# A change to a kernel

A Trainium2 kernel in Tile for eight cores. Each change is traced through the code before it is run; then its result is given, and at the end why.

## The inputs

From the reference program:

~~~python
kernel_name = 'mk_adaln_d1_jaxref_r4_396dff'
~~~

The reference program's inputs, by name, type and shape, before any split over the cores:

~~~text
L0_attn_x: bfloat16 [4, 1024, 256]
L0_attn_Wq: bfloat16 [256, 256]
L0_attn_bq: bfloat16 [256]
L0_attn_Wk: bfloat16 [256, 256]
L0_attn_bk: bfloat16 [256]
L0_attn_Wv: bfloat16 [256, 256]
L0_attn_bv: bfloat16 [256]
L0_attn_Wo: bfloat16 [256, 256]
L0_attn_bo: bfloat16 [256]
L0_ffn_wf: bfloat16 [256, 256]
L0_ffn_uf: bfloat16 [256, 256]
L0_ffn_bf: bfloat16 [256]
L0_ffn_wi: bfloat16 [256, 256]
L0_ffn_ui: bfloat16 [256, 256]
L0_ffn_bi: bfloat16 [256]
L0_ffn_wc: bfloat16 [256, 256]
L0_ffn_uc: bfloat16 [256, 256]
L0_ffn_bc: bfloat16 [256]
L0_ffn_wo: bfloat16 [256, 256]
L0_ffn_uo: bfloat16 [256, 256]
L0_ffn_bo: bfloat16 [256]
L0_ffn_in_c: bfloat16 [256]
L0_c: bfloat16 [4, 256]
L0_wmod: bfloat16 [256, 1536]
~~~

## The kernel

This version passes the check below.

~~~python
from concourse import mybir
import concourse.bass as bass
from concourse.masks import make_identity
F32 = mybir.dt.float32
BF = mybir.dt.bfloat16
ACT = mybir.ActivationFunctionType
ALU = mybir.AluOpType
AX = mybir.AxisListType
ET = mybir.EngineType
GROUPS = [list(range(8))]
EPS = 1e-5
SHIFT = 1.7 / 12.8
R_MIN, R_MAX = 1e-30, 1e28
ENGS = {ET.PE, ET.Activation, ET.DVE, ET.SP, ET.Pool}
def input_shard_spec():
    ab = ("core_a", "core_b")
    return {
        "L0_attn_x": (ab, None, None),
        "L0_c": (ab, None),
        "L0_attn_Wq": ("hbm", None),
        "L0_attn_Wk": ("hbm", None),
        "L0_attn_Wv": ("hbm", None),
        "L0_attn_bq": ("hbm",),
        "L0_attn_bv": ("hbm",),
    }
def flat(ap):
    n = len(ap.shape)
    names = " ".join("abcdef"[: n - 1])
    return ap.rearrange(f"p {names} -> p ({names})")
def kernel(tc, ins, outs):
    nc = tc.nc
    with (
        tc.sbuf_pool(name="const", bufs=1) as cp,
        tc.sbuf_pool(name="stage", bufs=2) as stp,
        tc.sbuf_pool(name="probs", bufs=4) as pp,
        tc.sbuf_pool(name="ph2", bufs=2) as p2,
        tc.psum_pool(name="psS", bufs=2) as psS,
        tc.psum_pool(name="psA", bufs=2) as psA,
        tc.psum_pool(name="psW", bufs=2) as psW,
    ):
        with tc.manual_schedule(engines=ENGS):
            miss, repeat = body(tc, nc, ins, outs[0], cp, stp, pp, p2, psS, psA, psW)
        redo = nc.values_load(miss[0:1, 0:1], min_val=0, max_val=1)
        with tc.If(redo > 0):
            repeat()
def body(tc, nc, ins, out, cp, stp, pp, p2, psS, psA, psW):
    x_d = ins["L0_attn_x"]
    row = lambda nm: ins[nm].rearrange("(o f) -> o f", o=1)
    xt = cp.tile([128, 8, 256], BF, name="xt")
    c_row = cp.tile([1, 256], BF, name="c_row")
    wmod = cp.tile([128, 2, 1536], BF, name="wmod")
    wmod_d = ins["L0_wmod"].rearrange("(k p) f -> p k f", p=128)
    wraw = {nm: cp.tile([128, 256], BF, name=f"{nm}_raw") for nm in ("Wk", "Wq", "Wv")}
    bq_row = cp.tile([1, 2, 4, 32], BF, name="bq_row")
    bvp = cp.tile([128, 128], BF, name="bvp")
    nc.vector.memset(bq_row[:], 0.0)
    def load_x(t, n):
        nc.sync.dma_start(out=xt[:, t : t + n, :], in_=x_d[0, 128 * t : 128 * (t + n), :].rearrange("(t p) f -> p t f", p=128))
    load_x(0, 2)
    nc.scalar.dma_start(out=c_row[:], in_=ins["L0_c"][:, :])
    load_x(2, 2)
    nc.scalar.dma_start(out=wmod[:, :, 0:512], in_=wmod_d[:, :, 0:512])
    nc.sync.dma_start(out=wraw["Wk"][:], in_=ins["L0_attn_Wk"][:, :])
    nc.sync.dma_start(out=wraw["Wq"][:], in_=ins["L0_attn_Wq"][:, :])
    nc.sync.dma_start(out=wraw["Wv"][:], in_=ins["L0_attn_Wv"][:, :])
    nc.sync.dma_start(
        out=bq_row[:, :, :, 0:16],
        in_=ins["L0_attn_bq"].rearrange("(o g j i) -> o g j i", o=1, g=2, j=4),
    )
    load_x(4, 4)
    nc.sync.dma_start(out=bvp[:], in_=row("L0_attn_bv").broadcast_to([128, 128]))
    xs2 = cp.tile([64, 2, 8, 256], BF, name="xs2")
    nc.sync.dma_start(out=xs2[:], in_=x_d[0, :, :].rearrange("(i s p) f -> p i s f", i=2, s=8))
    nc.sync.dma_start(out=wmod[:, :, 512:1536], in_=wmod_d[:, :, 512:1536])
    wo_a = cp.tile([128, 2, 256], BF, name="wo_a")
    nc.sync.dma_start(out=wo_a[:], in_=ins["L0_attn_Wo"].rearrange("(c p) f -> p c f", p=128))
    boB = cp.tile([4, 256], BF, name="boB")
    nc.sync.dma_start(out=boB[:], in_=row("L0_attn_bo").broadcast_to([4, 256]))
    wf_raw = {}
    for nm in ("wi", "wc", "wf", "wo", "ui", "uc", "uf", "uo"):
        w = cp.tile([128, 2, 256], BF, name=f"{nm}_raw")
        nc.sync.dma_start(out=w[:], in_=ins["L0_ffn_" + nm].rearrange("(c p) f -> p c f", p=128))
        wf_raw[nm] = w
    frow = cp.tile([128, 4, 256], BF, name="frow")
    inc_row = cp.tile([1, 256], BF, name="inc_row")
    ident = cp.tile([128, 128], BF, name="ident")
    make_identity(nc, ident[:])
    mhalf = cp.tile([128, 8], F32, name="mhalf")
    nc.gpsimd.memset(mhalf[:], -0.5)
    ones = cp.tile([128, 128], BF, name="ones")
    nc.vector.memset(ones[:], 1.0)
    wz = cp.tile([128, 512], BF, name="wz")
    nc.vector.memset(wz[:], 0.0)
    selmask = cp.tile([128, 128], BF, name="selmask")
    nc.vector.memset(selmask[:], 0.0)
    kmask = cp.tile([128, 2], F32, name="kmask")
    nc.vector.memset(kmask[:], 0.0)
    for j in range(4):
        nc.vector.memset(selmask[32 * j : 32 * j + 16, 32 * j + 16 : 32 * j + 17], -SHIFT)
        nc.vector.memset(kmask[32 * j : 32 * j + 32, j % 2 : j % 2 + 1], 1.0)
    wT = {nm: cp.tile([128, 2, 2, 4, 32], BF, name=f"{nm}T") for nm in ("Wk", "Wq")}
    nc.vector.memset(wT["Wk"][:], 0.0)
    nc.vector.memset(wT["Wq"][:], 0.0)
    attZ = [cp.tile([128, 1088], BF, name=f"attZ{i}") for i in range(2)]
    for a in attZ:
        nc.vector.memset(a[:], 0.0)
    nc.vector.memset(frow[:], 0.0)
    gpad = cp.tile([128, 2, 256], BF, name="gpad")
    boga = cp.tile([128, 256], BF, name="boga")
    nc.vector.memset(gpad[:], 0.0)
    nc.vector.memset(boga[:], 0.0)
    th = cp.tile([1, 256], F32, name="th")
    nc.scalar.activation(th[:], c_row[:], ACT.Tanh, scale=0.5)
    sil = cp.tile([1, 256], BF, name="sil")
    hc = cp.tile([1, 256], F32, name="hc")
    nc.scalar.activation(hc[:], c_row[:], ACT.Copy, scale=0.5)
    nc.vector.scalar_tensor_tensor(sil[:], th[:], 1.0, hc[:], op0=ALU.add, op1=ALU.mult)
    krow = cp.tile([128, 1], F32, name="krow")
    xn = cp.tile([128, 8, 256], BF, name="xn")
    hT = [cp.tile([128, 1024], BF, name=f"hT{d}") for d in range(2)]
    st = cp.tile([128, 8, 6], F32, name="st")
    mv = cp.tile([128, 8, 2], F32, name="mv")
    rs = cp.tile([128, 8], F32, name="rs")
    modA = cp.tile([128, 4], F32, name="modA")
    def ln_stats(p):
        for t in (2 * p, 2 * p + 1):
            nc.vector.bn_stats(st[:, t, :], xt[:, t, :])
        for t in (2 * p, 2 * p + 1):
            nc.vector.bn_aggr(mv[:, t, :], st[:, t, :])
        r = rs[:, 2 * p : 2 * p + 2]
        nc.vector.tensor_scalar(r, mv[:, 2 * p : 2 * p + 2, 1], EPS, None, op0=ALU.add)
        nc.gpsimd.tensor_tensor(r, r, mhalf[:, 0:2], op=ALU.pow)
    def ln_apply(p, eng=nc.vector):
        for t in (2 * p, 2 * p + 1):
            eng.tensor_scalar(xn[:, t, :], xt[:, t, :], mv[:, t, 0:1], rs[:, t : t + 1], op0=ALU.subtract, op1=ALU.mult)
    def h_transpose(p, pool, tag, act=False):
        if act:
            pts = [pool.tile([128, 2, 128], BF, name=tag)[:] for _ in range(2)]
        else:
            one = pool.tile([128, 2, 2, 128], BF, name=tag)
            pts = [one[:, 0], one[:, 1]]
        for d in range(2):
            for t in range(2):
                nc.tensor.transpose(pts[d][:, t, :], xn[:, 2 * p + t, 128 * d : 128 * d + 128], ident[:])
        for d in range(2):
            pt = pts[d]
            dst = hT[d][:, 256 * p : 256 * p + 256]
            if act and d == 0:
                nc.scalar.activation(dst, flat(pt), ACT.Identity, scale=modA[:, 2 + d : 3 + d], bias=modA[:, d : d + 1])
            else:
                nc.vector.tensor_scalar(dst, flat(pt), modA[:, 2 + d : 3 + d], modA[:, d : d + 1], op0=ALU.mult, op1=ALU.add)
    def warm(n):
        ps = psS.tile([128, 2, 512], F32, name="S")
        for _ in range(n):
            nc.tensor.matmul(ps[:, 0, :], lhsT=ones[:], rhs=wz[:], start=True, stop=True)
    warm(7)
    ps = psA.tile([128, 512], F32, name="acc")
    for k in range(2):
        nc.tensor.matmul(ps[:, k : k + 1], lhsT=sil[0:1, 128 * k : 128 * k + 128], rhs=ones[0:1, 0:1], start=True, stop=True)
    scT = cp.tile([128, 2], BF, name="scT")
    nc.scalar.activation(scT[:], ps[:, 0:2], ACT.Copy)
    warm(2)
    ln_stats(0)
    ln_stats(1)
    nc.vector.reduce_sum(krow[:], ident[:, 16:128:32], axis=AX.X)
    ln_apply(0)
    ln_apply(1)
    ps = psA.tile([128, 512], F32, name="acc")
    for m in range(4):
        for k in range(2):
            nc.tensor.matmul(ps[:, m : m + 1], lhsT=wmod[:, k, 128 * m : 128 * m + 128], rhs=scT[:, k : k + 1], start=(k == 0), stop=(k == 1))
    nc.scalar.activation(modA[:, 0:2], ps[:, 0:2], ACT.Copy)
    nc.scalar.activation(modA[:, 2:4], ps[:, 2:4], ACT.Copy, bias=1.0)
    awk = cp.tile([128, 2, 2, 4, 32], BF, name="awk")
    def turn_w(nm):
        pt = psW.tile([128, 2, 128], BF, name="w")
        for d in range(2):
            nc.tensor.transpose(pt[:, d, :], wraw[nm][:, 128 * d : 128 * d + 128], ident[:])
        src = pt[:].rearrange("p d (g j i) -> p g d j i", g=2, j=4)
        for d in range(2):
            nc.scalar.activation(wT[nm][:, :, d, :, 0:16], src[:, :, d], ACT.Copy)
    turn_w("Wk")
    nc.scalar.activation(awk[:], wT["Wk"][:], ACT.Abs)
    warm(2)
    h_transpose(0, psA, "acc", act=True)
    turn_w("Wq")
    wvT = cp.tile([128, 2, 128], BF, name="wvT")
    pt = psS.tile([128, 2, 128], BF, name="S")
    for d in range(2):
        nc.tensor.transpose(pt[:, d, :], wraw["Wv"][:, 128 * d : 128 * d + 128], ident[:])
    nc.vector.tensor_copy(wvT[:], pt[:])
    warm(1)
    h_transpose(1, psA, "acc", act=True)
    ps = psW.tile([128, 512], F32, name="w")
    for g in range(2):
        nc.tensor.matmul(ps[:, 2 + g : 3 + g], lhsT=bq_row[0:1, g].rearrange("o j i -> o (j i)"), rhs=ones[0:1, 0:1], start=True, stop=True)
    for g in range(2):
        for d in range(2):
            nc.tensor.matmul(ps[:, g : g + 1], lhsT=awk[:, g, d].rearrange("p j i -> p (j i)"), rhs=ones[:, 0:1], start=(d == 0), stop=(d == 1))
    kb = cp.tile([128, 4], F32, name="kb")
    nc.vector.tensor_copy(kb[:], ps[:, 0:4])
    bqc = kb[:, 2:4]
    bq4 = cp.tile([128, 2], F32, name="bq4")
    nc.vector.tensor_scalar(bq4[:], bqc, 0.25, None, op0=ALU.mult)
    sel = cp.tile([128, 2, 128], BF, name="sel")
    for g in range(2):
        nc.vector.tensor_scalar(sel[:, g, :], selmask[:], kb[:, g : g + 1], None, op0=ALU.mult)
    kX = [cp.tile([128, 1024], BF, name=f"kX{g}") for g in range(2)]
    qX = [cp.tile([128, 1024], BF, name=f"qX{g}") for g in range(2)]
    kZ = [cp.tile([128, 1024], BF, name=f"kZ{pr}") for pr in range(4)]
    vaug = cp.tile([128, 8, 8, 17], BF, name="vaug")
    nc.gpsimd.memset(vaug[:, :, :, 16:17], 1.0)
    rowmask = cp.tile([128, 1], F32, name="rowmask")
    def wcol(nm, g, d):
        return wT[nm][:, g, d].rearrange("p j i -> p (j i)")
    def k_proj(g, lh, pool, tag):
        pk = pool.tile([128, 512], F32, name=tag)
        for d in range(2):
            nc.tensor.matmul(pk[:], lhsT=wcol("Wk", g, d), rhs=hT[d][:, 512 * lh : 512 * lh + 512], start=(d == 0), stop=(d == 1))
        return pk
    def k_evac(g, lh, pk):
        nc.vector.tensor_scalar(kX[g][:, 512 * lh : 512 * lh + 512], pk[:], krow[:], None, op0=ALU.add)
    def k_mask(pr, lh, eng=nc.vector):
        sl = slice(512 * lh, 512 * lh + 512)
        eng.tensor_scalar(kZ[pr][:, sl], kX[pr // 2][:, sl], kmask[:, pr % 2 : pr % 2 + 1], None, op0=ALU.mult)
    def q_proj(g, qb, pool, tag, act=False):
        pq = pool.tile([128, 512], F32, name=tag)
        sl = slice(512 * qb, 512 * qb + 512)
        for d in range(2):
            nc.tensor.matmul(pq[:], lhsT=wcol("Wq", g, d), rhs=hT[d][:, sl], start=(d == 0), stop=(d == 1))
        yield 1
        aq = stp.tile([128, 512], BF, name="aq")
        if act:
            nc.scalar.activation(aq[:], pq[:], ACT.Abs, bias=bqc[:, g : g + 1])
        else:
            ab = stp.tile([128, 512], BF, name="aqb")
            nc.vector.tensor_scalar(ab[:], pq[:], bqc[:, g : g + 1], None, op0=ALU.add)
            nc.vector.scalar_tensor_tensor(aq[:], ab[:], -1.0, ab[:], op0=ALU.mult, op1=ALU.max)
        yield 1
        nc.tensor.matmul(pq[:], lhsT=sel[:, g, :], rhs=aq[:], start=False, stop=True, skip_group_check=True)
        if act and g == 0:
            nc.scalar.activation(qX[g][:, sl], pq[:], ACT.Identity, scale=0.25, bias=bq4[:, g : g + 1])
        else:
            nc.vector.tensor_scalar(qX[g][:, sl], pq[:], bqc[:, g : g + 1], 0.25, op0=ALU.add, op1=ALU.mult)
        yield 1
    def v_proj(half, pool, tag):
        pv = pool.tile([128, 4, 128], F32, name=tag)
        for t in range(4):
            kt = 4 * half + t
            for d in range(2):
                nc.tensor.matmul(pv[:, t, :], lhsT=hT[d][:, 128 * kt : 128 * kt + 128], rhs=wvT[:, d, :], start=(d == 0), stop=(d == 1))
        nc.vector.tensor_tensor(
            vaug[:, 4 * half : 4 * half + 4, :, 0:16],
            pv[:].rearrange("p t (h i) -> p t h i", i=16),
            bvp[:].rearrange("p (h i) -> p h i", i=16).unsqueeze(1).broadcast_to([128, 4, 8, 16]), op=ALU.add,
        )
        if half == 0:
            nc.vector.tensor_scalar(vaug[0:1, 0, :, 0:16], vaug[0:1, 0, :, 0:16], 0.5, None, op0=ALU.mult)
    qg = [q_proj(0, 0, psW, "w", act=True), q_proj(1, 0, psW, "w", act=True)]
    next(qg[0])
    pk = k_proj(0, 0, psA, "acc")
    next(qg[0])
    ln_stats(2)
    k_evac(0, 0, pk)
    k_mask(0, 0)
    next(qg[1])
    next(qg[0])
    v_proj(0, psA, "acc")
    next(qg[1])
    ln_apply(2)
    rall = cp.tile([128, 2, 4, 2, 4], F32, name="rall")
    St, Pt = {}, {}
    atn = {}
    accs = {}
    def emit_S(units, u):
        if u >= len(units):
            return
        qb, pr, kt = units[u]
        S = St[u] = psS.tile([128, 2, 512], F32, name="S")
        for hh in range(2):
            sl = slice(64 * hh, 64 * hh + 64)
            nc.tensor.matmul(S[:, hh, :], lhsT=kZ[pr][sl, 128 * kt : 128 * kt + 128], rhs=qX[pr // 2][sl, 512 * qb : 512 * qb + 512], start=True, stop=True)
    def emit_exp(u):
        P = Pt[u] = pp.tile([128, 2, 512], BF, name="P")
        nc.scalar.activation(P[:], St.pop(u)[:], ACT.Exp)
    def opens(units, u, trio):
        qb, pr, kt = units[u]
        return kt == 0 and not (trio and qb == 0 and pr in (1, 2))
    def last(qb, pr):
        return qb == 1 and pr == 3
    def emit_AV(units, u, trio):
        qb, pr, kt = units[u]
        P = Pt.pop(u)
        shared = trio and qb == 0 and pr < 3
        new = opens(units, u, trio)
        if new:
            accs[0 if shared else pr] = [psA.tile([128, 3, 2, 4, 17], F32, name="acc") for _ in range(1 if last(qb, pr) else 2)]
        acc = [a[:, pr if shared else 0] for a in accs[0 if shared else pr]]
        split = 1 if last(qb, pr) else 2
        for hh in range(2):
            h = 4 * (pr // 2) + pr % 2 + 2 * hh
            for qt in range(4):
                for kh in range(split):
                    sl = slice(128 // split * kh, 128 // split * (kh + 1))
                    nc.tensor.matmul(
                        acc[kh][:, hh, qt, :], lhsT=P[sl, hh, 128 * qt : 128 * qt + 128], rhs=vaug[sl, kt, h, :],
                        start=(new and hh == 0 and qt == 0), stop=(kt == 7 and hh == 1 and qt == 3), skip_group_check=True,
                    )
        if kt == 7:
            if pr == 0:
                atn[qb] = p2.tile([128, 4, 128], BF, name="atn")
            if split == 1:
                part = acc[0]
            else:
                both = stp.tile([128, 2, 4, 17], F32, name="part")
                nc.vector.tensor_copy(both[:], acc[1])
                nc.vector.tensor_tensor(both[:], both[:], acc[0], op=ALU.add)
                part = both[:]
            r = rall[:, qb, pr]
            nc.vector.reciprocal(r, part[:, :, :, 16])
            h = 4 * (pr // 2) + pr % 2
            nc.vector.tensor_tensor(
                atn[qb][:].rearrange("p t (h i) -> p h t i", i=16)[:, h : h + 3 : 2], part[:, :, :, 0:16],
                r.unsqueeze(3).broadcast_to([128, 2, 4, 16]), op=ALU.mult,
            )
    def send_att(qb):
        pt = psW.tile([128, 4, 128], BF, name="w")
        for qt in range(4):
            nc.tensor.transpose(pt[:, qt, :], atn[qb][:, qt, :], ident[:])
        attT = p2.tile([128, 512], BF, name="attT")
        nc.vector.tensor_copy(attT[:], flat(pt[:]))
        dst = attZ[qb][:, 64:1088].rearrange("p (r c) -> p r c", c=128)[:, :, 0:64]
        with tc.collective(replica_groups=GROUPS, shared_outs=[dst], sems=1) as cc:
            (sem,) = cc.sems
            inc = cc.remote_dma_broadcast_einops(
                dst, attT[:].rearrange("p (s l) -> p s l", s=8), remote_sem=sem, rearrange="R p S f -> S p R f",
            )
            cc.wait_inc(sem, inc, acquire=[dst])
    scs = cp.tile([128, 8, 2], BF, name="scs")
    scall = cp.tile([128, 8, 2], BF, name="scall")
    nc.gpsimd.tensor_copy(scs[:], scT[:].unsqueeze(1).broadcast_to([128, 8, 2]))
    xr = cp.tile([64, 2, 8, 256], BF, name="xr")
    xrow = cp.tile([128, 2, 2, 256], BF, name="xrow")
    with tc.collective(replica_groups=GROUPS, shared_outs=[xr[:], scall[:]], sems=1) as cc:
        (sem,) = cc.sems
        inc = cc.remote_dma_broadcast_einops(scall[:], scs[:], remote_sem=sem, rearrange="R p S f -> S p R f")
        for i in range(2):
            inc += cc.remote_dma_broadcast_einops(xr[:, i], xs2[:, i], remote_sem=sem, rearrange="R p S f -> S p R f")
        cc.wait_inc(sem, inc, acquire=[xr[:], scall[:]])
    for n, nm in enumerate(("bf", "bi", "bc", "bo")):
        nc.sync.dma_start(out=frow[0:1, n, :], in_=row("L0_ffn_" + nm))
    nc.sync.dma_start(out=inc_row[:], in_=row("L0_ffn_in_c"))
    xr_v = xr[:].rearrange("p i (b bb h) f -> bb h p i b f", b=2, bb=2)
    for bb in range(2):
        for i in range(2):
            nc.sync.dma_start(out=xrow[64 * bb : 64 * bb + 64, i], in_=xr_v[bb, 0][:, i])
    W2, ph = {}, {}
    def projections_rest():
        next(qg[1])
        k_mask(1, 0)
        yield 1
        ln_stats(3)
        yield 1
        p = k_proj(1, 0, psW, "w")
        k_evac(1, 0, p)
        k_mask(2, 0)
        yield 1
        h_transpose(2, psW, "w")
        ln_apply(3)
        yield 1
        yield 1
        h_transpose(3, psW, "w")
        yield 1
        yield 1
        p = k_proj(0, 1, psW, "w")
        k_evac(0, 1, p)
        k_mask(0, 1)
        yield 1
        k_mask(1, 1)
        v_proj(1, psW, "w")
        yield 1
        p = k_proj(1, 1, psW, "w")
        k_evac(1, 1, p)
        k_mask(2, 1)
        yield 1
        k_mask(3, 0)
        k_mask(3, 1)
        yield 1
    def q_rest():
        qs = [q_proj(g, 1, psW, "w") for g in range(2)]
        for order in ((0,), (0, 1), (1,), (), (0,), (1,)):
            for g in order:
                next(qs[g])
                yield 1
    def prep():
        scale = {"wi": 0.5, "wf": 0.5, "ui": 0.25, "uf": 0.25, "uc": 0.5, "uo": 0.5}
        sc4 = scall[:, 0::2, :]
        def turn(nm):
            raw = wo_a if nm == "Wo" else wf_raw[nm]
            pt = psW.tile([128, 2, 2, 128], BF, name="w")
            for i in range(2):
                for o in range(2):
                    nc.tensor.transpose(pt[:, i, o, :], raw[:, o, 128 * i : 128 * i + 128], ident[:])
            w = W2[nm] = cp.tile([128, 2, 256], BF, name=f"{nm}_T")
            nc.vector.tensor_scalar(flat(w[:]), flat(pt[:]), scale.get(nm, 1.0), None, op0=ALU.mult)
            if nm[0] == "u":
                h = W2[nm + "h"] = cp.tile([128, 2, 256], BF, name=f"{nm}_H")
                nc.gpsimd.tensor_scalar(flat(h[:]), flat(w[:]), 0.5, None, op0=ALU.mult)
        def ga_rows(n):
            ps = psW.tile([128, 2, 256], F32, name="w")
            for m in range(2):
                b = 2 * n + m
                nc.tensor.matmul(ps[:, m, :], lhsT=ident[:, b : b + 1].broadcast_to([128, 128]), rhs=gpad[:, 0, :], start=True, stop=True)
            gaB = stp.tile([128, 2, 256], BF, name="gaB")
            nc.vector.tensor_copy(gaB[:], ps[:])
            for m in range(2):
                nc.gpsimd.tensor_tensor(wob[:, 2 * n + m], W2["Wo"][:], gaB[:, m : m + 1, :].broadcast_to([128, 2, 256]), op=ALU.mult)
        turn("Wo")
        yield 1
        ps = psW.tile([4, 2, 256], F32, name="w")
        for n, col in enumerate((512, 1280)):
            for k in range(2):
                nc.tensor.matmul(ps[:, n, :], lhsT=sc4[:, :, k], rhs=wmod[:, k, col : col + 256], start=(k == 0), stop=(k == 1))
        yield 1
        sg = cp.tile([4, 2, 256], F32, name="sg")
        nc.vector.tensor_scalar(sg[:], ps[:], 0.0, -0.5, op0=ALU.is_ge, op1=ALU.add)
        ab = cp.tile([4, 2, 256], F32, name="ab")
        nc.vector.scalar_tensor_tensor(ab[:], sg[:], 4.0, ps[:], op0=ALU.mult, op1=ALU.mult)
        yield 1
        turn("wf")
        nc.vector.scalar_tensor_tensor(gpad[0:4], ab[:], 0.5, sg[:], op0=ALU.max, op1=ALU.mult)
        yield 1
        turn("wi")
        nc.vector.tensor_tensor(boga[0:4], boB[0:4], gpad[0:4, 0, :], op=ALU.mult)
        selb = W2["selb"] = cp.tile([128, 4, 64], BF, name="selb")
        nc.vector.tensor_copy(selb[:], ident[:, 0:4].unsqueeze(2).broadcast_to([128, 4, 64]))
        yield 1
        wob = W2["wob"] = cp.tile([128, 4, 2, 256], BF, name="wob")
        ga_rows(0)
        yield 1
        turn("wc")
        yield 1
        ga_rows(1)
        yield 1
        turn("wo")
        yield 1
        gbB = W2["gbB"] = cp.tile([128, 2, 256], BF, name="gbB")
        ps = psW.tile([128, 2, 256], F32, name="w")
        for b2 in range(2):
            nc.tensor.matmul(ps[:, b2, :], lhsT=selb[:, 2 * b2 : 2 * b2 + 2, :].rearrange("p b l -> p (b l)"), rhs=gpad[:, 1, :], start=True, stop=True)
        nc.vector.tensor_copy(gbB[:], ps[:])
        yield 1
        for nm in ("uf", "ui", "uc", "uo"):
            turn(nm)
            yield 1
        ps = psW.tile([128, 512], F32, name="w")
        for k in range(2):
            nc.tensor.matmul(ps[:, k : k + 1], lhsT=inc_row[0:1, 128 * k : 128 * k + 128], rhs=ones[0:1, 0:1], start=True, stop=True)
        for m in range(4):
            for k in range(2):
                nc.tensor.matmul(ps[:, 8 + 4 * m : 12 + 4 * m], lhsT=wmod[:, k, 768 + 128 * m : 896 + 128 * m], rhs=sc4[:, :, k], start=(k == 0), stop=(k == 1))
        e0 = W2["e0"] = cp.tile([128, 2, 64], BF, name="e0")
        nc.vector.tensor_scalar(e0[:], ps[:, 0:2].unsqueeze(2).broadcast_to([128, 2, 64]), 2.0, None, op0=ALU.mult)
        modB = W2["modB"] = cp.tile([128, 4, 4], F32, name="modB")
        nc.vector.tensor_copy(flat(modB[:])[:, 0:8], ps[:, 8:16])
        nc.vector.tensor_scalar(flat(modB[:])[:, 8:16], ps[:, 16:24], 1.0, None, op0=ALU.add)
        brow = W2["brow"] = cp.tile([128, 3, 256], BF, name="brow")
        nc.vector.tensor_scalar(brow[:, 0:2, :], frow[:, 0:2, :], 0.5, None, op0=ALU.mult)
        nc.vector.tensor_copy(brow[:, 2, :], frow[:, 2, :])
        brow0 = W2["brow0"] = cp.tile([128, 3, 256], BF, name="brow0")
        nc.vector.tensor_copy(brow0[:], brow[:])
        yield 1
        yield 1
        for lo, nms in ((0, ("uf", "ui")), (2, ("uc",))):
            ps = psW.tile([1, 2, 256], F32, name="w")
            for n, nm in enumerate(nms):
                for i in range(2):
                    nc.tensor.matmul(ps[:, n, :], lhsT=e0[:, i, 0:1], rhs=W2[nm][:, i, :], start=(i == 0), stop=(i == 1))
            nn = len(nms)
            nc.vector.tensor_tensor(brow0[0:1, lo : lo + nn, :], ps[:, 0:nn, :], brow[0:1, lo : lo + nn, :], op=ALU.add)
            yield 1
    def bank(kind):
        if kind == "S":
            return psS.tile([128, 2, 512], F32, name="S")[:, 0, :]
        if kind == "A":
            return psA.tile([128, 512], F32, name="acc")[:]
        return psW.tile([128, 512], F32, name="w")[:]
    def rows_in(piece, kind, act=False, slow=False):
        az = attZ[piece]
        st = p2.tile([128, 2, 6], F32, name="st2")
        mv = p2.tile([128, 2, 2], F32, name="mv2")
        rs = [p2.tile([128, 1], F32, name=f"rs2{b2}") for b2 in range(2)]
        x1 = p2.tile([128, 2, 256], F32, name="x1")
        x1n = [p2.tile([128, 256], BF, name=f"x1n{b2}") for b2 in range(2)]
        h2 = [p2.tile([128, 2, 128], BF, name=f"h2{b2}") for b2 in range(2)]
        ph[piece] = (h2, x1)
        ps = [bank(kind)[:, 0:256] for _ in range(2)]
        def own(b2):
            nc.tensor.matmul(ps[b2], lhsT=ident[:], rhs=xrow[:, piece, b2, :], start=True, stop=False, skip_group_check=True)
            nc.tensor.matmul(ps[b2], lhsT=W2["selb"][:, 2 * b2 : 2 * b2 + 2, :].rearrange("p b l -> p (b l)"), rhs=boga[:], start=False, stop=False, skip_group_check=True)
        def attended(b2):
            for bb in range(2):
                for hf in range(2):
                    R = 4 * b2 + 2 * bb + hf
                    o = 128 * R if bb else 128 * R + 64
                    nc.tensor.matmul(ps[b2], lhsT=az[:, o : o + 128], rhs=W2["wob"][:, 2 * b2 + bb, hf, :], start=False, stop=(bb == 1 and hf == 1), skip_group_check=True)
        def stats(b2):
            nc.vector.bn_stats(st[:, b2, :], ps[b2])
            nc.vector.bn_aggr(mv[:, b2, :], st[:, b2, :])
            nc.vector.tensor_scalar(rs[b2][:], mv[:, b2, 1:2], EPS, None, op0=ALU.add)
            nc.gpsimd.tensor_tensor(rs[b2][:], rs[b2][:], mhalf[:, 0:1], op=ALU.pow)
        def normal(b2):
            nc.vector.tensor_scalar(x1n[b2][:], ps[b2], mv[:, b2, 0:1], rs[b2][:], op0=ALU.subtract, op1=ALU.mult)
            if act:
                nc.scalar.activation(x1[:, b2, :], ps[b2], ACT.Copy)
            else:
                nc.vector.tensor_copy(x1[:, b2, :], ps[b2])
        def turn(b2):
            pt = psW.tile([128, 2, 128], BF, name="w")
            for i in range(2):
                nc.tensor.transpose(pt[:, i, :], x1n[b2][:, 128 * i : 128 * i + 128], ident[:])
            return pt
        def modulate(b2, pt):
            for bb in range(2):
                b = 2 * b2 + bb
                for i in range(2):
                    sl = slice(64 * bb, 64 * bb + 64)
                    nc.vector.tensor_scalar(
                        h2[b2][:, i, sl], pt[:, i, sl], W2["modB"][:, 2 + i, b : b + 1], W2["modB"][:, i, b : b + 1],
                        op0=ALU.mult, op1=ALU.add,
                    )
        if slow:
            own(0)
            yield 1
            own(1)
            yield 1
            attended(0)
            stats(0)
            yield 1
            attended(1)
            yield 1
            normal(0)
            yield 1
            yield 1
            modulate(0, turn(0))
            stats(1)
            yield 1
            yield 1
            normal(1)
            yield 1
            yield 1
            modulate(1, turn(1))
            yield 1
        else:
            own(0)
            own(1)
            yield 1
            attended(0)
            attended(1)
            stats(0)
            stats(1)
            yield 1
            normal(0)
            yield 1
            pt = turn(0)
            normal(1)
            modulate(0, pt)
            yield 1
            modulate(1, turn(1))
            yield 1
    def cell(piece, kind, split=False, flags=False, queue=None, slow=False):
        h2, x1 = ph[piece]
        gates = ("f", "i", "c")
        Gs = {}
        def g_bias(b):
            G = Gs[b] = bank(kind)[:, 0:384].rearrange("p (n o l) -> p n o l", n=3, o=2)
            br = W2["brow" if b else "brow0"]
            for n in range(3):
                for o in range(2):
                    nc.tensor.matmul(G[:, n, o, :], lhsT=br[:, n, 128 * o : 128 * o + 128], rhs=ones[:, 0:64], start=(n == 0 and o == 0), stop=False, skip_group_check=True)
        def g_x(b):
            for i in range(2):
                for n, nm in enumerate(gates):
                    for o in range(2):
                        nc.tensor.matmul(
                            Gs[b][:, n, o, :], lhsT=W2["w" + nm][:, i, 128 * o : 128 * o + 128], rhs=h2[b // 2][:, i, 64 * (b % 2) : 64 * (b % 2) + 64],
                            start=False, stop=(b == 0 and i == 1), skip_group_check=True,
                        )
        def g_u(G, half, u):
            for n, nm in enumerate(gates):
                for o in range(2):
                    for i in range(2):
                        nc.tensor.matmul(
                            G[:, n, o, :], lhsT=W2["u" + nm + half][:, i, 128 * o : 128 * o + 128], rhs=u[:, i, :],
                            start=False, stop=(half == "" and i == 1), skip_group_check=True,
                        )
        g_bias(0)
        yield 1
        g_x(0)
        yield 1
        if slow:
            yield 1
        e = W2["e0"]
        for b in range(4):
            G = Gs[b]
            if b:
                if split:
                    g_u(G, "h", u2)
                    g_u(G, "", u1)
                else:
                    g_u(G, "", e)
                yield 1
                if slow:
                    yield 1
            T = p2.tile([128, 3, 2, 64], F32, name="T")
            nc.scalar.activation(T[:, 0], G[:, 0], ACT.Tanh)
            nc.scalar.activation(T[:, 1:3], G[:, 1:3], ACT.Tanh)
            if b < 3:
                u1 = p2.tile([128, 2, 64], BF, name="u1")
                u2 = p2.tile([128, 2, 64], BF, name="u2")
                nc.vector.scalar_tensor_tensor(u2[:], T[:, 0], 1.0, e[:], op0=ALU.add, op1=ALU.mult)
                nc.vector.scalar_tensor_tensor(u1[:], T[:, 1], 1.0, T[:, 2], op0=ALU.add, op1=ALU.mult)
                e = p2.tile([128, 2, 64], F32 if split else BF, name=f"en{split}")
                nc.vector.scalar_tensor_tensor(e[:], u2[:], 0.5, u1[:], op0=ALU.mult, op1=ALU.add)
                if slow:
                    yield 1
                g_bias(b + 1)
                g_x(b + 1)
            else:
                H = bank(kind).rearrange("p (b f) -> p b f", b=2)
                nc.tensor.matmul(H, lhsT=ones[:], rhs=frow[:, 3:4, :].broadcast_to([128, 2, 256]), start=True, stop=False, skip_group_check=True)
                for b2 in range(2):
                    for i in range(2):
                        nc.tensor.matmul(H[:, b2, :], lhsT=h2[b2][:, i, :], rhs=W2["wo"][:, i, :], start=False, stop=False, skip_group_check=True)
                u1 = p2.tile([128, 2, 2, 64], BF, name="u1d")
                u2 = p2.tile([128, 2, 2, 64], BF, name="u2d")
                for bb in range(2):
                    nc.vector.scalar_tensor_tensor(u2[:, :, bb], T[:, 0], 1.0, e[:], op0=ALU.add, op1=ALU.mult)
                for bb in range(2):
                    nc.vector.scalar_tensor_tensor(u1[:, :, bb], T[:, 1], 1.0, T[:, 2], op0=ALU.add, op1=ALU.mult)
                while slow and not ended:
                    yield 1
            if b < 3 or not slow:
                yield 1
        for half, u in (("h", u2), ("", u1)):
            for i in range(2):
                nc.tensor.matmul(
                    H, lhsT=flat(u[:])[:, 128 * i : 128 * i + 128], rhs=W2["uo" + half][:, i : i + 1, :].broadcast_to([128, 2, 256]),
                    start=False, stop=(half == "" and i == 1), skip_group_check=True,
                )
        yield 2
        y = [p2.tile([128, 256], BF, name="y0"), p2.tile([128, 258], BF, name="y1")]
        ya = [p2.tile([128, 8, 256], BF, name="ya0"), p2.tile([128, 8, 258], BF, name="ya1")]
        tt = p2.tile([128, 2, 256], BF, name="tt")
        for b2 in range(2):
            nc.scalar.activation(tt[:, b2], H[:, b2, :], ACT.Tanh)
        yield 2
        if flags:
            nc.vector.tensor_copy(y[1][:, 256:258], W2["good"][:].broadcast_to([128, 2]))
        else:
            nc.vector.memset(y[1][:, 256:258], 0.0)
        for b2 in range(2):
            nc.vector.tensor_tensor(tt[:, b2], tt[:, b2], W2["gbB"][:, b2], op=ALU.mult)
            nc.vector.tensor_tensor(y[b2][:, 0:256], tt[:, b2], x1[:, b2], op=ALU.add)
        with tc.collective(replica_groups=GROUPS, shared_outs=[ya[0][:], ya[1][:]], sems=2) as cc:
            incs = [
                cc.remote_dma_broadcast_einops(ya[b2][:], y[b2][:], remote_sem=cc.sems[b2], repeat="R p f -> S p R f")
                for b2 in range(2)
            ]
            for b2 in range(2):
                cc.wait_inc(cc.sems[b2], incs[b2], acquire=[ya[b2][:]])
        yield 2
        od = out.rearrange("(b bb) (i r p) f -> i bb b p r f", bb=2, i=2, r=8)
        for b2 in range(2):
            for bb in range(2):
                q = nc.scalar if queue and bb else nc.sync
                q.dma_start(out=od[piece, bb, b2], in_=ya[b2][64 * bb : 64 * bb + 64, :, 0:256])
        W2["ya"] = ya[1]
        yield 2
    def count_good():
        lim = cp.tile([128, 4], F32, name="lim")
        good = cp.tile([128, 1], BF, name="good")
        rv = rall[:].rearrange("p a b c d -> p (a b c d)")
        nc.vector.tensor_reduce(lim[:, 0:1], rv, axis=AX.X, op=ALU.min)
        nc.vector.tensor_reduce(lim[:, 1:2], rv, axis=AX.X, op=ALU.max)
        nc.vector.tensor_scalar(lim[:, 2:3], lim[:, 0:1], R_MIN, None, op0=ALU.is_ge)
        nc.vector.tensor_scalar(lim[:, 3:4], lim[:, 1:2], R_MAX, None, op0=ALU.is_le)
        okb = cp.tile([128, 1], BF, name="okb")
        nc.vector.tensor_tensor(okb[:], lim[:, 2:3], lim[:, 3:4], op=ALU.mult)
        W2["okb"], W2["good"] = okb, good
    def sum_good():
        ps = psA.tile([128, 512], F32, name="acc")
        nc.tensor.matmul(ps[:, 0:1], lhsT=ones[:], rhs=W2["okb"][:], start=True, stop=True)
        nc.vector.tensor_copy(W2["good"][:], ps[:, 0:1])
    def side():
        yield from projections_rest()
        yield from q_rest()
        yield from prep()
        while not ready:
            yield 1
        yield 1
        yield 1
        send_att(0)
        for _ in range(4):
            yield 1
        yield from rows_in(0, "W", slow=True)
        yield from cell(0, "W", slow=True)
    def true_max_shift():
        nc.vector.tensor_scalar(rowmask[:], krow[:], -1.0, 1.0, op0=ALU.mult, op1=ALU.add)
        mx = cp.tile([128, 4, 128], BF, name="mx")
        m1 = cp.tile([128, 1], F32, name="m1")
        nc.vector.memset(mx[:], 0.0)
        for g in range(2):
            nc.vector.tensor_scalar(qX[g][:], qX[g][:], rowmask[:], None, op0=ALU.mult)
            for qb in range(2):
                for qt in range(4):
                    for j in range(4):
                        S = psS.tile([128, 2, 512], F32, name="S")
                        o = 512 * qb + 128 * qt
                        rows = slice(64 * (j // 2), 64 * (j // 2) + 64)
                        for kh in range(2):
                            nc.tensor.matmul(S[:, kh, :], lhsT=qX[g][rows, o : o + 128], rhs=kZ[2 * g + j % 2][rows, 512 * kh : 512 * kh + 512], start=True, stop=True)
                        nc.vector.tensor_reduce(m1[:], flat(S[:]), axis=AX.X, op=ALU.max)
                        nc.vector.tensor_scalar(mx[:, qt, 32 * j + 16 : 32 * j + 17], m1[:], -1.0, None, op0=ALU.mult)
                pt = psW.tile([128, 4, 128], BF, name="w")
                for qt in range(4):
                    nc.tensor.transpose(pt[:, qt, :], mx[:, qt, :], ident[:])
                sl = slice(512 * qb, 512 * qb + 512)
                nc.vector.tensor_tensor(qX[g][:, sl], qX[g][:, sl], flat(pt[:]), op=ALU.add)
    ready, ended = [], []
    halves = lambda qb: [(qb, pr, kt) for k0 in (0, 4) for pr in range(3) for kt in range(k0, k0 + 4)]
    whole = lambda qb, *prs: [(qb, pr, kt) for pr in prs for kt in range(8)]
    def attention(units, sg, trio=False):
        emit_S(units, 0)
        next(sg, None)
        emit_S(units, 1)
        behind = []
        for u in range(len(units)):
            emit_exp(u)
            emit_S(units, u + 2)
            behind.append(u)
            if not (u and opens(units, u, trio)):
                for v in behind:
                    emit_AV(units, v, trio)
                behind = []
            next(sg, None)
            if units[u] == (0, 3, 7):
                ready.append(1)
            if not trio and units[u] == (0, 3, 7):
                send_att(0)
        ended.append(1)
        send_att(1)
    first = side()
    attention(halves(0) + whole(0, 3) + whole(1, 0, 1, 2, 3), first, trio=True)
    rows = rows_in(1, "A", act=True)
    second = cell(1, "S", split=True, flags=True, queue=1)
    for turn in "00wr1wrrr1r10110d1s1":
        if turn == "r":
            next(rows)
        elif turn == "d":
            count_good()
        elif turn == "s":
            sum_good()
        elif turn == "w":
            warm(4)
        elif turn == "0":
            while next(first, 2) < 2:
                pass
        else:
            next(second)
    for _ in second:
        pass
    cnt = cp.tile([128, 1], F32, name="cnt")
    miss = cp.tile([128, 1], mybir.dt.int32, name="miss")
    nc.vector.tensor_reduce(cnt[:], W2["ya"][:, :, 256], axis=AX.X, op=ALU.min)
    nc.vector.tensor_scalar(miss[:], cnt[:], 127.5, None, op0=ALU.is_lt)
    def repeat():
        true_max_shift()
        attention(whole(0, 0, 1, 2, 3) + whole(1, 0, 1, 2, 3), iter(()))
        for piece in range(2):
            for _ in rows_in(piece, "A"):
                pass
            for _ in cell(piece, "S"):
                pass
    return miss, repeat
~~~

## The check

Each version is built for the chip and then run in the instruction-level simulator with its race detector on. The run must end, and the outputs must be finite and agree with the reference within bounds. A version can fail by a data race, a semaphore race, a deadlock, NaN or inf, wrong values, a read of memory that it has not written, or a refusal by the build. The simulator fills memory that was never written with NaN and refuses most reads of bytes that still belong to an earlier tile. Tile gives a tile its slot at its first write; tiles of one tag take their slots in the order in which the code first writes them, while other ready work may be reordered; a deadlock over slots is found when the kernel is built.

## Change 1, to the kernel above

~~~diff
--- before.py
+++ after.py
@@ -427,32 +427,20 @@
         ab = cp.tile([4, 2, 256], F32, name="ab")
         nc.vector.scalar_tensor_tensor(ab[:], sg[:], 4.0, ps[:], op0=ALU.mult, op1=ALU.mult)
         yield 1
+        nc.vector.scalar_tensor_tensor(gpad[0:4], ab[:], 0.5, sg[:], op0=ALU.max, op1=ALU.mult)
         turn("wf")
-        nc.vector.scalar_tensor_tensor(gpad[0:4], ab[:], 0.5, sg[:], op0=ALU.max, op1=ALU.mult)
-        yield 1
-        turn("wi")
+        yield 1
         nc.vector.tensor_tensor(boga[0:4], boB[0:4], gpad[0:4, 0, :], op=ALU.mult)
         selb = W2["selb"] = cp.tile([128, 4, 64], BF, name="selb")
         nc.vector.tensor_copy(selb[:], ident[:, 0:4].unsqueeze(2).broadcast_to([128, 4, 64]))
-        yield 1
         wob = W2["wob"] = cp.tile([128, 4, 2, 256], BF, name="wob")
+        yield 1
         ga_rows(0)
         yield 1
-        turn("wc")
+        turn("wi")
         yield 1
         ga_rows(1)
         yield 1
-        turn("wo")
-        yield 1
-        gbB = W2["gbB"] = cp.tile([128, 2, 256], BF, name="gbB")
-        ps = psW.tile([128, 2, 256], F32, name="w")
-        for b2 in range(2):
-            nc.tensor.matmul(ps[:, b2, :], lhsT=selb[:, 2 * b2 : 2 * b2 + 2, :].rearrange("p b l -> p (b l)"), rhs=gpad[:, 1, :], start=True, stop=True)
-        nc.vector.tensor_copy(gbB[:], ps[:])
-        yield 1
-        for nm in ("uf", "ui", "uc", "uo"):
-            turn(nm)
-            yield 1
         ps = psW.tile([128, 512], F32, name="w")
         for k in range(2):
             nc.tensor.matmul(ps[:, k : k + 1], lhsT=inc_row[0:1, 128 * k : 128 * k + 128], rhs=ones[0:1, 0:1], start=True, stop=True)
@@ -464,12 +452,21 @@
         modB = W2["modB"] = cp.tile([128, 4, 4], F32, name="modB")
         nc.vector.tensor_copy(flat(modB[:])[:, 0:8], ps[:, 8:16])
         nc.vector.tensor_scalar(flat(modB[:])[:, 8:16], ps[:, 16:24], 1.0, None, op0=ALU.add)
+        yield 1
+        turn("uf")
+        yield 1
+        turn("wc")
         brow = W2["brow"] = cp.tile([128, 3, 256], BF, name="brow")
         nc.vector.tensor_scalar(brow[:, 0:2, :], frow[:, 0:2, :], 0.5, None, op0=ALU.mult)
         nc.vector.tensor_copy(brow[:, 2, :], frow[:, 2, :])
+        yield 1
+        turn("ui")
         brow0 = W2["brow0"] = cp.tile([128, 3, 256], BF, name="brow0")
         nc.vector.tensor_copy(brow0[:], brow[:])
         yield 1
+        turn("uc")
+        yield 1
+        turn("wo")
         yield 1
         for lo, nms in ((0, ("uf", "ui")), (2, ("uc",))):
             ps = psW.tile([1, 2, 256], F32, name="w")
@@ -479,6 +476,14 @@
             nn = len(nms)
             nc.vector.tensor_tensor(brow0[0:1, lo : lo + nn, :], ps[:, 0:nn, :], brow[0:1, lo : lo + nn, :], op=ALU.add)
             yield 1
+        turn("uo")
+        yield 1
+        gbB = W2["gbB"] = cp.tile([128, 2, 256], BF, name="gbB")
+        ps = psW.tile([128, 2, 256], F32, name="w")
+        for b2 in range(2):
+            nc.tensor.matmul(ps[:, b2, :], lhsT=selb[:, 2 * b2 : 2 * b2 + 2, :].rearrange("p b l -> p (b l)"), rhs=gpad[:, 1, :], start=True, stop=True)
+        nc.vector.tensor_copy(gbB[:], ps[:])
+        yield 1
     def bank(kind):
         if kind == "S":
             return psS.tile([128, 2, 512], F32, name="S")[:, 0, :]
@@ -566,7 +571,9 @@
             normal(1)
             modulate(0, pt)
             yield 1
-            modulate(1, turn(1))
+            pt = turn(1)
+            yield 1
+            modulate(1, pt)
             yield 1
     def cell(piece, kind, split=False, flags=False, queue=None, slow=False):
         h2, x1 = ph[piece]
@@ -638,23 +645,20 @@
                     nc.vector.scalar_tensor_tensor(u2[:, :, bb], T[:, 0], 1.0, e[:], op0=ALU.add, op1=ALU.mult)
                 for bb in range(2):
                     nc.vector.scalar_tensor_tensor(u1[:, :, bb], T[:, 1], 1.0, T[:, 2], op0=ALU.add, op1=ALU.mult)
-                while slow and not ended:
-                    yield 1
-            if b < 3 or not slow:
-                yield 1
+            yield 1
         for half, u in (("h", u2), ("", u1)):
             for i in range(2):
                 nc.tensor.matmul(
                     H, lhsT=flat(u[:])[:, 128 * i : 128 * i + 128], rhs=W2["uo" + half][:, i : i + 1, :].broadcast_to([128, 2, 256]),
                     start=False, stop=(half == "" and i == 1), skip_group_check=True,
                 )
-        yield 2
+        yield 1
         y = [p2.tile([128, 256], BF, name="y0"), p2.tile([128, 258], BF, name="y1")]
         ya = [p2.tile([128, 8, 256], BF, name="ya0"), p2.tile([128, 8, 258], BF, name="ya1")]
         tt = p2.tile([128, 2, 256], BF, name="tt")
         for b2 in range(2):
             nc.scalar.activation(tt[:, b2], H[:, b2, :], ACT.Tanh)
-        yield 2
+        yield 1
         if flags:
             nc.vector.tensor_copy(y[1][:, 256:258], W2["good"][:].broadcast_to([128, 2]))
         else:
@@ -662,6 +666,8 @@
         for b2 in range(2):
             nc.vector.tensor_tensor(tt[:, b2], tt[:, b2], W2["gbB"][:, b2], op=ALU.mult)
             nc.vector.tensor_tensor(y[b2][:, 0:256], tt[:, b2], x1[:, b2], op=ALU.add)
+        while slow and not ended:
+            yield 1
         with tc.collective(replica_groups=GROUPS, shared_outs=[ya[0][:], ya[1][:]], sems=2) as cc:
             incs = [
                 cc.remote_dma_broadcast_einops(ya[b2][:], y[b2][:], remote_sem=cc.sems[b2], repeat="R p f -> S p R f")
@@ -693,16 +699,21 @@
         nc.tensor.matmul(ps[:, 0:1], lhsT=ones[:], rhs=W2["okb"][:], start=True, stop=True)
         nc.vector.tensor_copy(W2["good"][:], ps[:, 0:1])
     def side():
-        yield from projections_rest()
-        yield from q_rest()
-        yield from prep()
-        while not ready:
-            yield 1
-        yield 1
-        yield 1
-        send_att(0)
-        for _ in range(4):
-            yield 1
+        since = 0
+        for steps in (projections_rest(), q_rest(), prep()):
+            for _ in steps:
+                yield 1
+                since += len(ready)
+                if since == 2:
+                    send_att(0)
+        while since < 2:
+            yield 1
+            since += len(ready)
+            if since == 2:
+                send_att(0)
+        while since < 7:
+            yield 1
+            since += 1
         yield from rows_in(0, "W", slow=True)
         yield from cell(0, "W", slow=True)
     def true_max_shift():
@@ -754,7 +765,7 @@
     attention(halves(0) + whole(0, 3) + whole(1, 0, 1, 2, 3), first, trio=True)
     rows = rows_in(1, "A", act=True)
     second = cell(1, "S", split=True, flags=True, queue=1)
-    for turn in "00wr1wrrr1r10110d1s1":
+    for turn in "0r1dwrwsrr1r1r0110111":
         if turn == "r":
             next(rows)
         elif turn == "d":
@@ -762,7 +773,7 @@
         elif turn == "s":
             sum_good()
         elif turn == "w":
-            warm(4)
+            warm(3)
         elif turn == "0":
             while next(first, 2) < 2:
                 pass
~~~

### Trace

1. The diff, in order.
   - `prep`: the `gpad` write goes ahead of `turn("wf")`. `boga`, `selb` and `wob` share a step. `wi`, `modB`/`e0`, `uf`, `wc`, `brow`, `ui`, `brow0`, `uc`, `wo`, the `brow0` loop, `uo` and `gbB` are reordered. It touches tag `w` of `psW` (2 slots) and single-slot `const` tiles.
   - Fast `rows_in`: `turn(1)` and `modulate(1, pt)` are split by a yield, giving six steps for five; one `w` tile is held across it.
   - `cell`: the `ended` wait moves from before the output matmuls to just before the collective, and two `yield 2` become `yield 1`.
   - `side`: a counter `since` places `send_att(0)`, possibly inside other generators.
   - The closing string becomes `"0r1dwrwsrr1r1r0110111"`, and `warm(4)` becomes `warm(3)`. It touches psS `S`, psA `acc` and psW `w`, two slots each.

2. Who writes each moved `prep` operand? `gpad[0:4]` needs `ab` and `sg`, written one step before. `ga_rows(0)` reads `wob` (bound one step before), `W2["Wo"]` and `gpad`, all earlier. The `modB` step reads `inc_row`, `wmod` and `sc4`; their loads and the `scall` collective are issued before attention starts. The `brow0` loop reads `e0`, `uf`, `ui`, `uc`, `brow` and `brow0`; the turns stand at steps 27, 29 and 30 (numbered in step 3) and the loop at 32 and 33. `gbB` reads `selb` and `gpad[:, 1, :]`, both earlier. Operands and engines are unchanged. Every read follows its write under the same name.

3. Could `send_att(0)` land in `q_rest`, where two `w` tiles are live, or before `atn[0]` is done? `projections_rest` yields 11 times and `q_rest` 1+2+1+0+1+1 = 6, so `prep` starts at call 18. Its new steps are: Wo 18, `sc4` matmul 19, `ab` 20, `wf` 21, `boga` 22, `ga_rows(0)` 23, `wi` 24, `ga_rows(1)` 25, `modB` 26, `uf` 27, `wc` 28, `ui` 29, `uc` 30, `wo` 31, loop 32 and 33, `uo` 34, `gbB` 35. `attention` makes one call first, then one per unit, so unit u makes call u+2. `(0, 3, 7)` is unit 31 (24 + 7), and `ready` grows after call 33. Call 34 makes `since` 1; call 35 makes it 2 and sends before `gbB`. At unit 31, `emit_AV` ran before `ready.append`, so `atn[0]` is written. At that point the `uo` tile's evacuation is already emitted, so a slot comes free. `since` equals 2 once only, hence one send.

4. Does `rows_in(0, "W", slow=True)` still fit? `since` reaches 7 in call 40, so `own(0)` is at 40, `attended(0)` 42, `normal(0)` 44 and `turn(0)` 46. The two accumulators fill both `w` slots until `normal(0)` gives one back, before `turn(0)`. `normal(1)` is at 48 and `turn(1)` at 50. The step closes.

5. Where does cell 0 stand when attention ends? There are 64 units, hence 65 calls. `g_bias(0)` is at 51, the b=0 tanh at 54, b=1 at 58, b=2 at 62, and the b=3 `g_u` at 64; call 65 takes the slow yield. `send_att(1)` then needs one `w` slot while `Gs[3]` holds the other; `Gs[2]` was read by tanh at 62. Enough.

6. Does the new `0` run correctly? The first `0` executes the b=3 tanh, `H`, the output matmuls, `y` and the collective, up to its first `yield 2`. `ended` is already set. `W2["gbB"]` has been there since call 35. The second `0` (index 14) stores and sets `W2["ya"]`; the third returns its default 2. Cell 1 finishes in `for _ in second`, so `miss` reads the flagged `ya`. That order holds.

7. Index the string: 0:`0`, 1:`r`, 2:`1`, 3:`d`, 4:`w`, 5:`r`, 6:`w`, 7:`s`, 8:`r`, 9:`r`, 10:`1`, 11:`r`, 12:`1`, 13:`r`, 14:`0`, 15:`1`, 16:`1`, 17:`0`, 18 to 20:`1`. Six `r` match the six yields of fast `rows_in`. `ph[1]` is set at 1, before `next(second)` at 2. `modulate(0)` at 9 precedes `g_x(0)` at 10; `modulate(1)` at 13 precedes `g_x(2)` at 16. The names and data are in order.

8. psS in that stretch: `g_bias(0)` at 2 takes one `S` slot until the tanh at 12. Each `warm(3)` takes the other, has no reader and gives it back. `g_bias(1)` at 12 finds a slot. psW: `turn(1)` at 11 is held until 13, with no other live `w` tile. Both pools suffice.

9. psA in that stretch: is there a slot for `sum_good`? `rows` is `rows_in(1, "A", act=True)`, and `ps = [bank(kind)[:, 0:256] for _ in range(2)]` makes two `acc` tiles. At index 1, `own(0)` and `own(1)` write both, so both slots of `psA` (`bufs=2`) are taken. Index 5 runs `attended` and `stats`, which leave both live: `normal(0)` still reads `ps[0]` at index 8, and `normal(1)` reads `ps[1]` at index 9. Index 7 calls `sum_good`, whose `psA.tile([128, 512], F32, name="acc")` is a third `acc` tile, first written by the `ones` × `okb` matmul. It must wait for the readers in `normal(0)`.

10. Can `normal(0)` run ahead of that matmul? `sum_good` also emits `nc.vector.tensor_copy(W2["good"][:], ps[:, 0:1])` at index 7, and `normal(0)` begins with `nc.vector.tensor_scalar(x1n[b2][:], ps[b2], ...)` at index 8. The body stands in `tc.manual_schedule(engines=ENGS)`, with PE, Activation and DVE all in `ENGS`, so the written order is taken as each queue's order. The Trainium skill states that VectorE's and ScalarE's queues are strict FIFO (PSUM page). The circle is: matmul waits for the slot; slot waits for `normal(0)` on VectorE; `normal(0)` sits behind the copy; the copy waits for the matmul. ScalarE's `x1` copy of `ps[0]` alone does not free the slot. In the earlier string `s` came after all five `r`, so both accumulators had been read.

11. Weighing: steps 2 to 8 close. Steps 9 and 10 give a slot cycle independent of timing, and such a cycle shows while the kernel is built. The one doubt is whether the builder may lift `normal(0)` over the blocked copy; `manual_schedule` speaks against it. The forecast is a deadlock over the `acc` slots of `psA`, at `sum_good`.

Verdict before the run: it deadlocks (chance of passing: 7 in 100).

### Result

The version deadlocked.

~~~text
concourse.bass_interp.DeadlockException: Deadlock detected!
Tile acc_2213 (needed by I-2214, InstMatmult from kernel.py::699) is waiting for a slot of tag 'acc' (without tag= or offset=, a tile's tag is its name) of pool 'psA' (bufs=2); all of that tag's slots are held by acc_2168, acc_2169.
If the tiles on a line above must be live at the same time, raise bufs= for their tag or give some of them another tag.
Core 0, ins I-2215, InstTensorCopy from kernel.py::700 deadlocked waiting for instruction I-2214, InstMatmult from kernel.py::699 to complete in instruction I-2215
Core 0, ins I-2216, InstTensorScalarPtr from kernel.py::518 deadlocked waiting for instruction I-2215, InstTensorCopy from kernel.py::700 to start in instruction I-2216
Core 0, ins I-2217, InstActivation from kernel.py::520 deadlocked waiting for instruction I-2216, InstTensorScalarPtr from kernel.py::518 to complete in instruction I-2217
Core 0, ins I-2219, InstMatmult from kernel.py::526 deadlocked waiting for instruction I-2216, InstTensorScalarPtr from kernel.py::518 to complete in instruction I-2219
Core 0, ins I-2219, InstMatmult from kernel.py::526 deadlocked waiting for instruction I-2214, InstMatmult from kernel.py::699 to start in instruction I-2219
Core 0, ins I-2220, InstMatmult from kernel.py::526 deadlocked waiting for instruction I-2216, InstTensorScalarPtr from kernel.py::518 to complete in instruction I-2220
Core 0, ins I-2220, InstMatmult from kernel.py::526 deadlocked waiting for instruction I-2219, InstMatmult from kernel.py::526 to start in instruction I-2220
Core 0, ins I-2221, InstTensorScalarPtr from kernel.py::518 deadlocked waiting for instruction I-2216, InstTensorScalarPtr from kernel.py::518 to start in instruction I-2221
Core 0, ins I-2222, InstActivation from kernel.py::520 deadlocked waiting for instruction I-2221, InstTensorScalarPtr from kernel.py::518 to complete in instruction I-2222
Core 0, ins I-2222, InstActivation from kernels/tile_own_aed9c5d3805
~~~

## Trying a fix

Steps 9 and 10 found it: `acc_2213` is `sum_good`'s tile, `acc_2168` and `acc_2169` are the row accumulators, and I-2215 is the copy ahead of `normal(0)`'s I-2216. The early `s` set it off; it has to follow both `normal` calls, hence the fourth `r`.

~~~diff
--- before.py
+++ after.py
@@ -766,5 +766,5 @@
     rows = rows_in(1, "A", act=True)
     second = cell(1, "S", split=True, flags=True, queue=1)
-    for turn in "0r1dwrwsrr1r1r0110111":
+    for turn in "0r1dwrwrrs1r1r0110111":
         if turn == "r":
             next(rows)
~~~

At the new `s` every reader of both row accumulators is already written, and none waits for `sum_good`, so the circle is open. `okb` comes from the earlier `d`, and `good` is still written before cell 1's flagged copy in the final loop. The counts of `r`, `0` and `1` stay, as do the `w` and `S` slots. The remaining risk is a fault in the reordered sends or stores that the build's stop hid; it looks small. Chance of passing: 90 in 100.

The patched version passed the check.

The run confirms that the moved `s` removes the slot cycle and that the rest of change 1 passes; the patched version was not run on a chip. The patch cures the fault and gives up only the early place of the sum. "It has to follow both `normal` calls" is too strong: by the code, `normal(0)` reads the first accumulator for the last time, so `s` after the third `r` would also serve.

## Why change 1 failed

A slot of `psA` is held until the last reader of its tile, and under `manual_schedule` each engine keeps its written order; the message shows both. With both slots taken, the copy out of a new `acc` tile may therefore not be emitted on VectorE ahead of the VectorE read that is needed to free a slot. In the passing kernel the string `"00wr1wrrr1r10110d1s1"` protected these lines: all five `r` came before `s`.

On a chip. The build stops while the instructions are being ordered, so no program exists and nothing reaches a chip.

The trace in hindsight. The forecast held, and by the right cause. Steps 9 and 10 decided it, and both hold.

Recounted: 11 and 6 yields put `prep` at call 18, `gbB` at 35, `own(0)` at 40; six `r` match six steps. Step 2 is loose in two words: it lists `wob` as read by `ga_rows(0)` and `brow0` as read by the loop, but both are destinations there, so only their earlier binding (`wob`) and earlier copy (`brow0`) matter.

The doubt left in step 11, whether `normal(0)` could be lifted over the blocked copy, is settled by the message: `normal(0)` waits for that copy to start. Step 10 rested there on a reading of `manual_schedule`. That the rest of change 1 passes the check is shown by the patched version, which differs from the failing one in a single line, the closing string.

To carry over. When a hand-written emission order is changed, count at each moved step the live tiles of the tag it takes, and check whether the reader that would free a slot is emitted behind an instruction on the same engine that waits, directly or through others, for the new tile.
